# A change to a kernel

A Trainium2 kernel in raw Bass. Each change is traced through the code before it is run; then its result is given, and at the end why.

## The inputs

From the reference program:

~~~python
kernel_name = 'mk_flamingo_gated_d1_seqx_r2_9e9e82'
~~~

The reference program's inputs, by name, type and shape:

~~~text
x: float32 [32, 256, 512]
ctx_1024: float32 [32, 256, 512]
g_xattn: float32 [1]
g_ffn: float32 [1]
L0_xattn_w_q: float32 [512, 512]
L0_xattn_b_q: float32 [512]
L0_xattn_w_k: float32 [512, 512]
L0_xattn_b_k: float32 [512]
L0_xattn_w_v: float32 [512, 512]
L0_xattn_b_v: float32 [512]
L0_xattn_w_o: float32 [512, 512]
L0_xattn_b_o: float32 [512]
L0_ffn_weight: float32 [512, 512]
L0_ffn_bias: float32 [512]
~~~

## The kernel

This version passes the check below. Parts that the changes do not touch are left out, as marked.

~~~python
from contextlib import ExitStack
import concourse.bass as bass
from concourse import mybir
F32 = mybir.dt.float32
F32R = mybir.dt.float32r
BF16 = mybir.dt.bfloat16
F8 = mybir.dt.float8e4
ALU = mybir.AluOpType
ACT = mybir.ActivationFunctionType
AX = mybir.AxisListType
P = 128
HEADS = 16
LN_EPS = 1e-5
FP6_MAX = 7.5
SCALE_MIN = 1e-30
FP6_BLOCK = 32
MASKED = 1e37
GRID = 2.0 ** -6
TIE = 2.0 ** -20
SLOTS = HEADS
GROUP = 4
PT_LAG = 3
AV_HEADS = 2 * GROUP
AV_SLOTS = (11, 3)
AV_STEPS = (2, 3)
UNITS = [("cT", 0, 1), ("cT", 1, 1), ("q", 1, 2), ("dT", 0, 4), ("k", 0, 1), ("dT", 1, 4), ("f", 0, 4), ("xT", 0, 1),
         ("f", 1, 4), ("xT", 1, 1), ("o", 0, 3), ("o", 1, 3), ("q", 0, 1), ("v", 0, 1), ("k", 1, 1), ("v", 1, 1)]
LAST_O = ((1, ("dT", 0)), (4, ("dT", 1)), (4, ("o", 0)), (5, ("o", 1)), (9, ("f", 0)), (10, ("f", 1)))
BANKS = 4
PARTS = {"cT": 1, "xT": 1, "dT": 1, "q": 4, "k": 4, "v": 4, "o": 4, "f": 4}
SLOT_PARTS = (2, 4, 4, 1, 1, 5, 4, 2, 3, 4, 4, 1, 3, 3, 3, 2)
WEIGHT_SLOTS = {"k": (1, (0, 0, 0, 0)), "q": (1, (0, 0, 0, 0)), "v": (1, (6, 9, 9, 9)), "o": (1, (10, 12, 12, 13)),
                "f": (1, (13, 14, 14, 14))}
BIAS_SLOT = 1
ADD_SLOT = 14
WSCALE_SLOT = 8
ROUND_SLOT = 11
STAGES = 5
XB_SLOTS = (9, 12)
LN1_SLOT = 6
XN_SLOTS = (2, 3)
X_RING = 5
P_RING = 4
def fused_kernel(nc, x, ctx_in, g_xattn, g_ffn, w_q, b_q, w_k, b_k, w_v, b_v, w_o, b_o, w_f, b_f, out):
    B, S, D = x.shape
    T = S // P
    KC = D // P
    DK = D // HEADS
    NB = D // FP6_BLOCK
    SCALE = -float(DK) ** -0.5
    STEPS = B + STAGES - 1
    WEIGHTS = "kqvof"
    w_dram = dict(zip(WEIGHTS, (w_k, w_q, w_v, w_o, w_f)))
    STACK_DMAS = 3 * GROUP // 2
    assert T == 2 and GROUP * DK == P and KC * GROUP == HEADS
    def live(b):
        return not isinstance(b, int) or 0 <= b < B
    usual = [(u, part) for u, (kind, _, _) in enumerate(UNITS) for part in range(PARTS[kind])]
# ... lines 59 to 78 left out
    place_of = {who: n for n, who in enumerate(taken)}
    def at(i, n):
        return isinstance(i, int) and i == n
    def some(n):
        return not isinstance(n, int) or n > 0
    with ExitStack() as es:
        def sb(name, shape, dt=F32):
            return es.enter_context(nc.sbuf_tensor(name, shape, dt))
        def pb(name):
            return es.enter_context(nc.psum_tensor(name, [P, 512], F32))
        def sem(name):
            return es.enter_context(nc.semaphore(name))
        w_hi = {n: sb(f"w{n}_hi", [P, KC, D], F32R) for n in WEIGHTS}
        w_lo = {n: sb(f"w{n}_lo", [P, KC, D], F32R) for n in WEIGHTS}
        ident = sb("ident", [P, P])
        causal = sb("causal", [P, 2 * P], BF16)
        minus_half = sb("minus_half", [P, T])
# ... lines 96 to 98 left out
        bias_k = sb("bias_k", [P, KC])
        bias_v = sb("bias_v", [P, KC])
        add_o = sb("add_o", [P, D])
        add_f = sb("add_f", [P, D])
        xs_yz = sb("xs_yz", [P, X_RING + 1, T, D])
        xs, yz = xs_yz[:, :X_RING], xs_yz[:, X_RING]
        cs = sb("cs", [P, T, D])
        xn = sb("xn", [P, T, D])
        aT_hi = sb("aT_hi", [P, KC, S], F32R)
        aT_lo = sb("aT_lo", [P, KC, S], F32R)
        cT_hi = sb("cT_hi", [P, KC, S], F32R)
        cT_lo = sb("cT_lo", [P, KC, S], F32R)
        q_hi = sb("q_hi", [P, 2, S], F32R)
        q_lo = sb("q_lo", [P, 2, S], F32R)
        k_hi = sb("k_hi", [P, 2, S], F32R)
        k_lo = sb("k_lo", [P, 2, S], F32R)
        q_stack = sb("q_stack", [3 * DK, HEADS, S], F32R)
        k_stack = sb("k_stack", [3 * DK, HEADS, S], F32R)
# ... lines 117 to 123 left out
        oT_hi = sb("oT_hi", [P, KC, S], F32R)
        oT_lo = sb("oT_lo", [P, KC, S], F32R)
# ... lines 126 to 128 left out
        var1 = sb("var1", [P, T])
        rstd1 = sb("rstd1", [P, T])
# ... lines 131 to 140 left out
        raw = {"k": vs[:, :, :, :].rearrange("p n t d -> p (n t) d"), "q": x_places,
               "v": free[:, :KC * D].rearrange("p (c d) -> p c d", c=KC),
               "o": x_places, "f": xs_yz[:, X_RING - 1:].rearrange("p r t d -> p (r t) d")}
# ... lines 144 to 154 left out
        raw_in = {w: [sem(f"raw_{w}_in{n}") for n in range(2)] for w in WEIGHTS}
# ... lines 156 to 169 left out
        c_in = sem("c_in")
# ... lines 171 to 173 left out
        mo1 = sem("mo1")
        va1 = sem("va1")
        rs1 = sem("rs1")
        xn_ok = sem("xn_ok")
        xb_ok = sem("xb_ok")
        st2, mo2, va2, rs2 = sem("st2"), sem("mo2"), sem("va2"), sem("rs2")
        done = {k: sem(f"{k}_done") for k in ("xT", "cT", "dT", "q", "k", "v", "o", "f")}
        hi_ok = {k: sem(f"{k}_hi_ok") for k in ("xT", "cT", "dT", "q", "k", "oT")}
        left = {k: sem(f"{k}_left") for k in ("xT", "cT", "dT", "q", "k", "v", "o", "f")}
        s_done = sem("s_done")
        max_ok = sem("max_ok")
        p_ok = sem("p_ok")
        rden_ok = sem("rden_ok")
        div_ok = sem("div_ok")
        pT_done = sem("pT_done")
# ... lines 189 to 199 left out
        xf_ok = sem("xf_ok")
        def batch_of(t, b):
            return t[bass.ds(b, 1), :, :].rearrange("o (t p) d -> p (o t) d", p=P)
        def wide(a, n):
            return a.unsqueeze(2).to_broadcast([P, a.shape[1], n])
        def blocks(a):
            return a.rearrange("p (n w) -> p n w", w=FP6_BLOCK)
        def column(b):
            return b.rearrange("(c p) -> p c", p=P)
        def across(b):
            return b.partition_broadcast(P)
        def for_steps(step):
            for i in range(STEPS):
                step(i, i)
        def weight_chunks(i, slot):
            for n, w in enumerate(WEIGHTS):
                for c, its_slot in enumerate(WEIGHT_SLOTS[w][1]):
                    if at(i, WEIGHT_SLOTS[w][0]) and slot == its_slot:
                        yield KC * n + c, w, c
        def place(ph, lag):
            return (ph - lag) % X_RING
        def side(ph, lag):
            return (ph - lag) % 2
        def transposed_head(i, s):
            lag = 2 if s >= PT_LAG else 3
            return lag, i - lag, (s - PT_LAG) % SLOTS
        def finished(i, s, ago=1):
            n = SLOTS * i + s - ago
            for kind, half, b, part in work.get((n // SLOTS, n % SLOTS), ()):
                if part == PARTS[kind] - 1:
                    yield kind, half, b
        def bank_of(kind, half, b):
            return proj[place_of[kind, half, b] % BANKS]
        def bank_before(kind, half, b):
            n = place_of[kind, half, b] - BANKS
            return taken[n] if n >= 0 else None
        block = es.enter_context(nc.Block())
        @block.sync
        def _(sp):
            def load_weight(w):
                for n, arrived in enumerate(raw_in[w]):
                    cols = slice(n * D // 2, (n + 1) * D // 2)
                    sp.dma_start(raw[w][:, :, cols],
                                 w_dram[w][:, cols].rearrange("(c p) d -> p c d", p=P)).then_inc(arrived, 16)
            def load_first():
                load_weight("k")
                load_weight("q")
                for t, src in ((gates[:, 0:1], g_xattn), (gates[:, 1:2], g_ffn)):
                    sp.dma_start(t, across(src)).then_inc(small_in, 16)
                for t, src in ((bias_q, b_q), (bias_k, b_k), (bias_v, b_v)):
                    sp.dma_start(t[:, :], column(src), allow_slow_non_contiguous=True).then_inc(small_in, 16)
            def load_last():
                for n, arrived in enumerate(raw_in["f"]):
                    sp.dma_start(raw["f"][:, 2 * n:2 * n + 2, :],
                                 w_f[n * S:(n + 1) * S, :].rearrange("(c p) d -> p c d", p=P)).then_inc(arrived, 16)
                load_weight("v")
                for t, src in ((add_o, b_o), (add_f, b_f)):
                    sp.dma_start(t[:, :], across(src)).then_inc(added_in, 16)
                sp.wait_ge(wT_done, KC * (WEIGHTS.index("q") + 1))
                load_weight("o")
            def stack(kind, b, pair):
                dst, sources = (q_stack, (q_hi, q_lo, q_hi)) if kind == "q" else (k_stack, (k_hi, k_hi, k_lo))
                for j in range(GROUP):
                    for r, src in enumerate(sources):
                        h = 2 * GROUP * pair + j
                        sp.dma_start(dst[r * DK:(r + 1) * DK, h:h + GROUP + 1:GROUP, :].bitcast(F32),
                                     src[j * DK:(j + 1) * DK, :, :].bitcast(F32)).then_inc(
                                         stacked[kind][pair][j // 2], 16)
            def step(i, ph):
                if live(i - 2):
                    if some(n := HEADS * (i - 2)):
                        sp.wait_ge(max_ok, n)
                    sp.wait_ge(left["k"], 2 * (i - 2) + 2)
                    stack("k", i - 2, 1)
                if live(i):
                    if i == 1:
                        sp.wait_ge(xn_ok, 2)
                    elif 1 < i < X_RING:
                        sp.wait_ge(wT_done, KC * len(WEIGHTS))
                    elif i >= X_RING:
                        sp.wait_ge(out_moved, 16 * T * (i - X_RING + 1))
                    sp.dma_start(xs[:, place(ph, 0), :, :], batch_of(x, i)).then_inc(x_in, 16)
                    if some(n := 2 * i):
                        sp.wait_ge(done["cT"], n)
                    sp.dma_start(cs[:, :, :], batch_of(ctx_in, i)).then_inc(c_in, 16)
                if at(i, 0):
                    load_first()
                if at(i, 1):
                    load_last()
                if live(i - 2):
                    sp.wait_ge(left["q"], 2 * (i - 2) + 2)
                    stack("q", i - 2, 1)
                if live(i - 4):
                    for half in range(T):
                        sp.wait_ge(left["f"], 2 * (i - 4) + half + 1)
                        sp.dma_start(out[i - 4, half * P:(half + 1) * P, :], xs[:, place(ph, 4), half, :]).then_inc(
                            out_moved, 16)
                b = i - 1
                if live(b):
                    if some(b):
                        sp.wait_ge(max_ok, HEADS * (b - 1) + HEADS // 2)
                    else:
                        sp.wait_ge(left["k"], 2 * b + 1)
                    stack("k", b, 0)
                    sp.wait_ge(left["q"], 2 * b + 1)
                    stack("q", b, 0)
            for_steps(step)
            sp.wait_ge(out_moved, 16 * T * B)
        @block.gpsimd
        def _(pool):
            nc.gpsimd.memset(ident[:, :], 0.0).then_inc(consts, 1)
            nc.gpsimd.memset(causal[:, :], 0.0).then_inc(consts, 1)
            nc.gpsimd.memset(minus_half[:, :], -0.5).then_inc(consts, 1)
            pool.wait_ge(consts, 3)
            nc.gpsimd.affine_select(out=ident[:, :], in_=ident[:, :], compare_op=ALU.not_equal, fill=1.0, base=0,
                                    pattern=[[-1, P]], channel_multiplier=1).then_inc(ident_ok, 1)
            nc.gpsimd.affine_select(out=causal[:, P:], in_=causal[:, P:], compare_op=ALU.is_ge, fill=MASKED, base=0,
                                    pattern=[[-1, P]], channel_multiplier=1).then_inc(ident_ok, 1)
            def divide(b, h, sd):
                pool.wait_ge(rden_ok, HEADS * b + h + 1)
                for t, cols in enumerate((slice(0, P), slice(P, 3 * P))):
                    p = probs[:, h % P_RING, cols]
                    last = nc.gpsimd.tensor_tensor(p, p, rden[:, sd, t, h:h + 1].to_broadcast([P, (1 + t) * P]),
                                                   ALU.mult)
                last.then_inc(div_ok, 1)
            def deviation(b, t):
                pool.wait_ge(va2, 2 * b + t + 1)
                nc.gpsimd.tensor_tensor(rstd2[:, t:t + 1], var2[:, t:t + 1], minus_half[:, t:t + 1],
                                        ALU.pow).then_inc(rs2, 1)
            def scaled(b, t):
                pool.wait_ge(inv_ok, 2 * b + t + 1)
                nc.gpsimd.tensor_tensor(blocks(yz[:, t, :]), blocks(yz[:, t, :]),
                                        wide(blk_inv[:, t * NB:(t + 1) * NB], FP6_BLOCK),
                                        ALU.mult).then_inc(z_ok[t], 1)
            def dequantised(b, t):
                pool.wait_ge(ident_ok, 2)
                pool.wait_ge(y8_ok[t], b + 1)
                nc.gpsimd.tensor_tensor(blocks(yz[:, t, :]), blocks(y8[:, t, :]),
                                        wide(blk_up[:, t * NB:(t + 1) * NB], FP6_BLOCK),
                                        ALU.mult).then_inc(xd_ok, 1)
            def with_bias(b, t):
                pool.wait_ge(y_ok, 2 * b + t + 1)
                x1 = xs[:, b % X_RING, t, :]
                nc.gpsimd.tensor_tensor(x1, x1, add_f[:, :], ALU.add).then_inc(xf_ok, 1)
            def step(i, ph):
                if at(i, 1):
                    pool.wait_ge(wscale_ok, 4)
                    nc.gpsimd.tensor_tensor(blocks(wf_rows), blocks(wf_rows), wide(wblk_inv, FP6_BLOCK),
                                            ALU.mult).then_inc(wz_ok, 1)
                    pool.wait_ge(w8_ok, 1)
                    nc.gpsimd.tensor_tensor(blocks(wf_rows), blocks(w8_rows), wide(wblk_up, FP6_BLOCK),
                                            ALU.mult).then_inc(wd_ok, 1)
                for s in range(SLOTS):
                    lag, h = (2, s - 1) if s else (3, SLOTS - 1)
                    if live(i - lag):
                        divide(i - lag, h, side(ph, lag))
                    b = i - 1
                    if at(i, 1) and s == XB_SLOTS[0]:
                        pool.wait_ge(add_ok, 2)
                    if s in XB_SLOTS and live(b):
                        pool.wait_ge(xn_ok, 2 * b + 2)
                        xb = xs[:, place(ph, 1), XB_SLOTS.index(s), :]
                        nc.gpsimd.tensor_tensor(xb, xb, add_o[:, :], ALU.add).then_inc(xb_ok, 1)
                    if s == LN1_SLOT + 1 and live(i):
                        pool.wait_ge(va1, i + 1)
                        nc.gpsimd.tensor_tensor(rstd1[:, :], var1[:, :], minus_half[:, :], ALU.pow).then_inc(rs1, 1)
                    for ago, stage in ((1, deviation), (4, scaled), (7, dequantised), (9, with_bias)):
                        for kind, half, of in finished(i, s, ago):
                            if kind == "o":
                                stage(of, half)
            for_steps(step)
        @block.tensor
        def _(pe):
            pe.wait_ge(ident_ok, 1)
            def three(out, a_hi, a_lo, b_hi, b_lo, chunks=range(KC)):
                for c in chunks:
                    nc.tensor.matmul(out, a_hi(c), b_hi(c), start=c == 0, stop=False)
                    nc.tensor.matmul(out, a_hi(c), b_lo(c), start=False, stop=False)
                    last = nc.tensor.matmul(out, a_lo(c), b_hi(c), start=False, stop=c == KC - 1)
                return last
            def free_bank(kind, half, b):
                before = bank_before(kind, half, b)
                if before and before[0] == "av":
                    pe.wait_ge(olo_ok, 2 * before[2] + before[1] + 1)
                elif before and before[0] == "bias":
                    pe.wait_ge(add_ok, 1)
                elif before:
                    pe.wait_ge(left[before[0]], 2 * before[2] + before[1] + 1)
            def transpose_weight(u, w, c):
                if w == "f" and c == 0:
                    pe.wait_ge(wd_ok, 1)
                elif w != "f" and c % 2 == 0:
                    pe.wait_ge(raw_in[w][c // 2], 16)
                if u >= len(weight_ps):
                    pe.wait_ge(wlo_ok, u - len(weight_ps) + 1)
                for m in range(KC):
                    last = nc.tensor.transpose(weight_ps[u % len(weight_ps)][:, m * P:(m + 1) * P],
                                               raw[w][:, m, c * P:(c + 1) * P], ident[:, :])
                last.then_inc(wT_done, 1)
            def bias_through_o():
                pe.wait_ge(bv_lo_ok, 1)
                pe.wait_ge(wlo_ok, KC * (WEIGHTS.index("o") + 1))
                free_bank("bias", 0, 0)
                three(bank_of("bias", 0, 0)[:, :], lambda c: oT_hi[:, c, 0:P], lambda c: oT_lo[:, c, 0:P],
                      lambda c: w_hi["o"][:, c, :], lambda c: w_lo["o"][:, c, :]).then_inc(addo_done, 1)
            def scores(b, h):
                n = HEADS * b + h
                bank = s_ps[h % 2]
                if h % 8 in (0, 2):
                    pe.wait_ge(stacked["q"][h // 8][h % 8 // 2], STACK_DMAS * 16 * (b + 1))
                    pe.wait_ge(stacked["k"][h // 8][h % 8 // 2], STACK_DMAS * 16 * (b + 1))
                if some(n - 1):
                    pe.wait_ge(max_ok, n - 1)
                nc.tensor.matmul(bank[:, P:3 * P], q_stack[:, h, P:S], k_stack[:, h, :], start=True, stop=True)
                nc.tensor.matmul(bank[:, 0:P], q_stack[:, h, 0:P], k_stack[:, h, 0:P], start=True,
                                 stop=True).then_inc(s_done, 1)
            def transpose_probs(b, h):
                pe.wait_ge(div_ok, HEADS * b + h + 1)
                if some(n := 8 * b + h // 2):
                    pe.wait_ge(pT_odd if h % 2 else pT_even, n)
                for m in range(3):
                    last = nc.tensor.transpose(pT_ps[h % 2][:, m * P:(m + 1) * P],
                                               probs[:, h % P_RING, m * P:(m + 1) * P], ident[:, :])
                last.then_inc(pT_done, 1)
            def weigh_values(b, r, sd):
                pe.wait_ge(pT_even, 8 * b + 4 * r + 4)
                pe.wait_ge(pT_odd, 8 * b + 4 * r + 4)
                pe.wait_ge(left["v"], 2 * b + 2)
                free_bank("av", r, b)
                bank = bank_of("av", r, b)
# ... lines 430 to 439 left out
            def unit(kind, half, b, part):
                bank = bank_of(kind, half, b)
                if part == 0:
                    free_bank(kind, half, b)
                if part == 0 and at(b, 0) and kind in WEIGHTS:
                    pe.wait_ge(wlo_ok, KC * (WEIGHTS.index(kind) + 1))
                tok = slice(half * P, (half + 1) * P)
                if kind in ("xT", "cT", "dT"):
                    src = {"xT": xn, "cT": cs, "dT": yz}[kind]
                    if kind == "xT":
                        pe.wait_ge(xn_ok, 2 * b + half + 1)
                    elif kind == "cT":
                        pe.wait_ge(c_in, 16 * (b + 1))
                    else:
                        pe.wait_ge(xd_ok, 2 * b + half + 1)
                    for c in range(KC):
                        last = nc.tensor.transpose(bank[:, c * P:(c + 1) * P], src[:, half, c * P:(c + 1) * P],
                                                   ident[:, :])
                elif kind in ("q", "k"):
                    m = part // 2
                    hi, lo, src = (aT_hi, aT_lo, "xT") if kind == "q" else (cT_hi, cT_lo, "cT")
                    if part == 0:
                        pe.wait_ge(left[src], 2 * b + 2)
                    cols = slice((2 * half + m) * P, (2 * half + m + 1) * P)
                    last = three(bank[:, m * S:(m + 1) * S],
                                 lambda c: w_hi[kind][:, c, cols], lambda c: w_lo[kind][:, c, cols],
                                 lambda c: hi[:, c, :], lambda c: lo[:, c, :],
                                 range(part % 2 * KC // 2, (part % 2 + 1) * KC // 2))
                else:
                    hi, lo, src = {"v": (cT_hi, cT_lo, "cT"), "o": (oT_hi, oT_lo, None),
                                   "f": (aT_hi, aT_lo, "dT")}[kind]
                    if part == 0 and kind == "o":
                        pe.wait_ge(olo_ok, 2 * b + 2)
                    elif part == 0:
                        pe.wait_ge(left[src], 2 * b + half + 1)
                    last = three(bank[:, :], lambda c: hi[:, c, tok], lambda c: lo[:, c, tok],
                                 lambda c: w_hi[kind][:, c, :], lambda c: w_lo[kind][:, c, :], (part,))
                if part == PARTS[kind] - 1:
                    last.then_inc(done[kind], 1)
            def step(i, ph):
                if at(i, 2):
                    pe.wait_ge(wlo_ok, len(WEIGHTS) * KC)
                    pe.wait_ge(add_ok, 1)
                for s in range(SLOTS):
                    if live(i - 2):
                        scores(i - 2, s)
                    for r in range(2):
                        if s == AV_SLOTS[r] and live(i - AV_STEPS[r]):
                            weigh_values(i - AV_STEPS[r], r, side(ph, AV_STEPS[r]))
                    lag, b, h = transposed_head(i, s)
                    if live(b):
                        transpose_probs(b, h)
                    for kind, half, of, part in work.get((i, s), ()):
                        unit(kind, half, of, part)
                    for chunk in weight_chunks(i, s):
                        transpose_weight(*chunk)
                    if at(i, 1) and s == ADD_SLOT:
                        bias_through_o()
            for_steps(step)
        @block.scalar
        def _(act):
            def weight_hi(u, w, c):
                act.wait_ge(wT_done, u + 1)
                nc.scalar.activation(w_hi[w][:, c, :], weight_ps[u % len(weight_ps)][:, :], ACT.Copy,
                                     scale=weight_scale[w]).then_inc(whi_ok, 1)
            def gates_and_biases():
                act.wait_ge(small_in, 16 * 5)
                nc.scalar.activation(gate[:, :], gates[:, :], ACT.Tanh).then_inc(gate_ok, 1)
                nc.scalar.activation(bias_q[:, :], bias_q[:, :], ACT.Copy, scale=SCALE).then_inc(gate_ok, 1)
                nc.scalar.activation(oT_hi[:, :, 0:P], wide(bias_v[:, :], P), ACT.Copy).then_inc(bv_hi_ok, 1)
                act.wait_ge(gate_ok, 2)
            def exponentials(b, h, sd):
                n = HEADS * b + h
                act.wait_ge(max_ok, n + 1)
                for t, cols in enumerate((slice(0, P), slice(P, 3 * P))):
                    last = nc.scalar.activation(probs[:, h % P_RING, cols], probs[:, h % P_RING, cols], ACT.Exp,
                                                scale=-1.0, bias=neg_max[:, sd, t, h:h + 1],
                                                accum_out=den[:, sd, t, h:h + 1])
                last.then_inc(p_ok, 1)
            def unit(kind, half, b):
                bank = bank_of(kind, half, b)
                if kind in ("o", "f"):
                    return
                act.wait_ge(done[kind], 2 * b + half + 1)
                if kind == "v":
                    if some(n := 2 * (b - 1)):
                        act.wait_ge(av_done, n)
                    nc.scalar.activation(vs[:, side(b, 0), half, :], bank[:, :], ACT.Copy).then_inc(left["v"], 1)
                elif kind in ("q", "k"):
                    if some(n := b + half):
                        for e in range(2):
                            act.wait_ge(stacked[kind][1 - half][e], STACK_DMAS * 16 * n)
                    dst, bias = (q_hi, bias_q) if kind == "q" else (k_hi, bias_k)
                    for m in range(2):
                        last = nc.scalar.activation(dst[:, m, :], bank[:, m * S:(m + 1) * S], ACT.Identity,
                                                    bias=bias[:, 2 * half + m:2 * half + m + 1])
                    last.then_inc(hi_ok[kind], 1)
                else:
                    dst = cT_hi if kind == "cT" else aT_hi
                    if kind == "cT":
                        if some(n := 2 * b):
                            act.wait_ge(done["k"], n)
                            act.wait_ge(done["v"], n)
                    elif kind == "xT":
                        if some(n := 2 * (b - 3) + half + 1):
                            act.wait_ge(done["f"], n)
                    else:
                        act.wait_ge(done["q"], 2 * (min(b + 2, B - 1) if isinstance(b, int) else b + 2) + 2)
                    nc.scalar.activation(dst[:, :, half * P:(half + 1) * P],
                                         bank[:, :].rearrange("p (c k) -> p c k", c=KC),
                                         ACT.Copy).then_inc(hi_ok[kind], 1)
            def to_grid(b, t):
                act.wait_ge(gate_ok, 2)
                act.wait_ge(z_ok[t], b + 1)
                nc.scalar.activation(y8[:, t, :], yz[:, t, :], ACT.Copy, scale=GRID, bias=-TIE * GRID,
                                     saturate=False).then_inc(y8_ok[t], 1)
            def output_hi(b, r):
                act.wait_ge(av_done, 2 * b + r + 1)
                if some(n := 2 * b):
                    act.wait_ge(done["o"], n)
                nc.scalar.activation(oT_hi[:, 2 * r:2 * r + 2, :].rearrange("p m s -> p (m s)"),
                                     bank_of("av", r, b)[:, :],
                                     ACT.Copy).then_inc(hi_ok["oT"], 1)
            def step(i, ph):
                for s in range(SLOTS):
                    for kind, half, of in finished(i, s):
                        unit(kind, half, of)
                    for r in range(2):
                        if s == AV_SLOTS[r] + 1 and live(i - AV_STEPS[r]):
                            output_hi(i - AV_STEPS[r], r)
                    if live(i - 2):
                        exponentials(i - 2, s, side(ph, 2))
                    lag, b, h = transposed_head(i, s)
                    if live(b) and h % 2:
                        act.wait_ge(pT_done, HEADS * b + h + 1)
                        if some(n := 2 * b + h // AV_HEADS):
                            act.wait_ge(av_done, n)
                        nc.scalar.activation(probsT[:, h % AV_HEADS, :], pT_ps[1][:, 0:3 * P],
                                             ACT.Copy).then_inc(pT_odd, 1)
                    for chunk in weight_chunks(i, s - 1):
                        weight_hi(*chunk)
                    if at(i, 1) and s == BIAS_SLOT:
                        gates_and_biases()
                    if at(i, 1) and s == ROUND_SLOT:
                        act.wait_ge(wz_ok, 1)
                        nc.scalar.activation(w8_rows, wf_rows, ACT.Copy, scale=GRID, bias=-TIE * GRID,
                                             saturate=False).then_inc(w8_ok, 1)
                    for kind, half, of in finished(i, s, 6):
                        if kind == "o":
                            to_grid(of, half)
            for_steps(step)
        @block.vector
        def _(dve):
            def weight_lo(u, w, c):
                dve.wait_ge(whi_ok, u + 1)
                nc.vector.scalar_tensor_tensor(w_lo[w][:, c, :], weight_ps[u % len(weight_ps)][:, :], weight_scale[w],
                                               w_hi[w][:, c, :].bitcast(F32), ALU.mult,
                                               ALU.subtract).then_inc(wlo_ok, 1)
            def weight_scales():
                for arrived in raw_in["f"]:
                    dve.wait_ge(arrived, 16)
                nc.vector.tensor_reduce(wmax, blocks(wf_rows), AX.X, ALU.max,
                                        apply_absolute_value=True).then_inc(wscale_ok, 1)
                dve.wait_ge(wscale_ok, 1)
                nc.vector.tensor_scalar(wblk, wmax, 1.0 / FP6_MAX, SCALE_MIN, ALU.mult,
                                        ALU.max).then_inc(wscale_ok, 1)
                dve.wait_ge(wscale_ok, 2)
                nc.vector.reciprocal(wblk_inv, wblk).then_inc(wscale_ok, 1)
                nc.vector.tensor_scalar(wblk_up, wblk, 1.0 / GRID, None, ALU.mult).then_inc(wscale_ok, 1)
            def added():
                dve.wait_ge(added_in, 16 * 2)
                dve.wait_ge(addo_done, 1)
                nc.vector.scalar_tensor_tensor(add_o[:, :], add_o[:, :], gate[:, 0:1], bank_of("bias", 0, 0)[:, :], ALU.mult,
                                               ALU.add).then_inc(add_ok, 1)
                nc.vector.tensor_scalar(add_f[:, :], add_f[:, :], gate[:, 1:2], None, ALU.mult).then_inc(add_ok, 1)
            def bias_v_lo():
                dve.wait_ge(bv_hi_ok, 1)
                nc.vector.tensor_tensor(oT_lo[:, :, 0:P], wide(bias_v[:, :], P), oT_hi[:, :, 0:P].bitcast(F32),
                                        ALU.subtract).then_inc(bv_lo_ok, 1)
                dve.wait_ge(gate_ok, 2)
            def maxima(b, h, sd):
                n = HEADS * b + h
                if some(n - P_RING + 1):
                    dve.wait_ge(pT_done, n - P_RING + 1)
                dve.compute_val(n + 1)
                dve.wait_ge(ident_ok, 2)
                dve.wait_ge(s_done, n + 1)
                for t, cols in enumerate((slice(0, P), slice(P, 3 * P))):
                    last = nc.vector.tensor_tensor_reduce(
                        probs[:, h % P_RING, cols], s_ps[h % 2][:, cols], causal[:, (1 - t) * P:], 1.0, MASKED,
                        ALU.add, ALU.min, neg_max[:, sd, t, h:h + 1])
                last.then_inc(max_ok, 1)
            def moments(n, tiles, src, stats, mom, var, st, mo, va):
                for t in tiles:
                    last = nc.vector.bn_stats(stats[:, t, :], src[:, t, :])
                last.then_inc(st, 1)
                dve.wait_ge(ident_ok, 2)
                dve.wait_ge(st, n)
                for t in tiles:
                    last = nc.vector.bn_aggr(mom[:, t, :], stats[:, t, :])
                last.then_inc(mo, 1)
                dve.wait_ge(mo, n)
                nc.vector.tensor_scalar(var[:, tiles[0]:tiles[-1] + 1], mom[:, tiles[0]:tiles[-1] + 1, 1], LN_EPS, None,
                                        ALU.add).then_inc(va, 1)
            def unit(kind, half, b):
                bank = bank_of(kind, half, b)
                x1 = xs[:, b % X_RING]
                if kind in ("q", "k"):
                    dve.wait_ge(hi_ok[kind], 2 * b + half + 1)
                    hi, lo, bias = (q_hi, q_lo, bias_q) if kind == "q" else (k_hi, k_lo, bias_k)
                    for m in range(2):
                        last = nc.vector.scalar_tensor_tensor(
                            lo[:, m, :], bank[:, m * S:(m + 1) * S], bias[:, 2 * half + m:2 * half + m + 1],
                            hi[:, m, :].bitcast(F32), ALU.add, ALU.subtract)
                    last.then_inc(left[kind], 1)
                elif kind == "o":
                    dve.wait_ge(done["o"], 2 * b + half + 1)
                    dve.wait_ge(xb_ok, 2 * b + half + 1)
                    nc.vector.tensor_tensor(x1[:, half, :], bank[:, :], x1[:, half, :], ALU.add).then_inc(left["o"], 1)
                    dve.wait_ge(left["o"], 2 * b + half + 1)
                    moments(2 * b + half + 1, (half,), x1, stats2, mom2, var2, st2, mo2, va2)
                elif kind == "f":
                    dve.wait_ge(done["f"], 2 * b + half + 1)
                    dve.wait_ge(xf_ok, 2 * b + half + 1)
                    nc.vector.tensor_tensor(x1[:, half, :], bank[:, :], x1[:, half, :], ALU.add).then_inc(left["f"], 1)
                elif kind != "v":
                    dve.wait_ge(hi_ok[kind], 2 * b + half + 1)
                    hi, lo = (cT_hi, cT_lo) if kind == "cT" else (aT_hi, aT_lo)
                    tok = slice(half * P, (half + 1) * P)
                    nc.vector.tensor_tensor(lo[:, :, tok], bank[:, :].rearrange("p (c k) -> p c k", c=KC),
                                            hi[:, :, tok].bitcast(F32), ALU.subtract).then_inc(left[kind], 1)
            def reciprocals(b, h, sd):
                dve.wait_ge(p_ok, HEADS * b + h + 1)
                nc.vector.reciprocal(rden[:, sd, :, h], den[:, sd, :, h]).then_inc(rden_ok, 1)
            def output_lo(b, r):
                dve.wait_ge(hi_ok["oT"], 2 * b + r + 1)
                nc.vector.tensor_tensor(oT_lo[:, 2 * r:2 * r + 2, :].rearrange("p m s -> p (m s)"),
                                        bank_of("av", r, b)[:, :],
                                        oT_hi[:, 2 * r:2 * r + 2, :].rearrange("p m s -> p (m s)").bitcast(F32),
                                        ALU.subtract).then_inc(olo_ok, 1)
            def normalise(b, t):
                dve.wait_ge(rs2, 2 * b + t + 1)
                if some(b):
                    dve.wait_ge(done["dT"], 2 * b + t - 1)
                nc.vector.tensor_scalar(yz[:, t, :], xs[:, b % X_RING, t, :], mom2[:, t, 0:1], rstd2[:, t:t + 1],
                                        ALU.subtract, ALU.mult).then_inc(y_ok, 1)
            def block_maxima(b, t):
                dve.wait_ge(y_ok, 2 * b + t + 1)
                nc.vector.tensor_reduce(amax[:, t * NB:(t + 1) * NB], blocks(yz[:, t, :]), AX.X,
                                        ALU.max, apply_absolute_value=True).then_inc(amax_ok, 1)
            def scales(b, t):
                own = slice(t * NB, (t + 1) * NB)
                dve.wait_ge(amax_ok, 2 * b + t + 1)
                nc.vector.tensor_scalar(blk[:, own], amax[:, own], 1.0 / FP6_MAX, SCALE_MIN, ALU.mult,
                                        ALU.max).then_inc(blk_ok, 1)
                dve.wait_ge(blk_ok, 2 * b + t + 1)
                nc.vector.reciprocal(blk_inv[:, own], blk[:, own])
                nc.vector.tensor_scalar(blk_up[:, own], blk[:, own], 1.0 / GRID, None,
                                        ALU.mult).then_inc(inv_ok, 1)
            def normal_rows(b, t):
                dve.wait_ge(rs1, b + 1)
                if some(n := 2 * b):
                    dve.wait_ge(done["xT"], n)
                nc.vector.tensor_scalar(xn[:, t, :], xs[:, b % X_RING, t, :], mom1[:, t, 0:1], rstd1[:, t:t + 1],
                                        ALU.subtract, ALU.mult).then_inc(xn_ok, 1)
            def step(i, ph):
                for s in range(SLOTS):
                    if live(i - 2):
                        maxima(i - 2, s, side(ph, 2))
                    lag, h = (2, s - 1) if s else (3, SLOTS - 1)
                    if live(i - lag):
                        reciprocals(i - lag, h, side(ph, lag))
                    if s in XN_SLOTS and i > 1 and live(i - 1):
                        normal_rows(i - 1, XN_SLOTS.index(s))
                    lag, b, h = transposed_head(i, s)
                    if live(b) and h % 2 == 0:
                        dve.wait_ge(pT_done, HEADS * b + h + 1)
                        if some(n := 2 * b + h // AV_HEADS):
                            dve.wait_ge(av_done, n)
                        nc.vector.tensor_copy(probsT[:, h % AV_HEADS, :], pT_ps[0][:, 0:3 * P]).then_inc(pT_even, 1)
                    for ago, stage in ((4, scales), (3, block_maxima), (2, normalise)):
                        for kind, half, of in finished(i, s, ago):
                            if kind == "o":
                                stage(of, half)
                    for kind, half, of in finished(i, s):
                        unit(kind, half, of)
                    for r in range(2):
                        if s == AV_SLOTS[r] + 1 and live(i - AV_STEPS[r]):
                            output_lo(i - AV_STEPS[r], r)
                    for chunk in weight_chunks(i, s - 1):
                        weight_lo(*chunk)
                    if at(i, 1) and s == ADD_SLOT - 1:
                        bias_v_lo()
                    if at(i, 1) and s == WSCALE_SLOT:
                        weight_scales()
                    if at(i, 1) and s == ADD_SLOT + 1:
                        added()
                    if s == LN1_SLOT and live(i):
                        dve.wait_ge(x_in, 16 * (i + 1))
                        moments(i + 1, (0, 1), xs[:, place(ph, 0)], stats1, mom1, var1, st1, mo1, va1)
                    if i == 0 and s == SLOTS - 1:
                        for t in range(T):
                            normal_rows(0, t)
            for_steps(step)
_INS = ["x", "ctx_1024", "g_xattn", "g_ffn", "L0_xattn_w_q", "L0_xattn_b_q", "L0_xattn_w_k", "L0_xattn_b_k",
        "L0_xattn_w_v", "L0_xattn_b_v", "L0_xattn_w_o", "L0_xattn_b_o", "L0_ffn_weight", "L0_ffn_bias"]
def kernel(**inputs):
# ... lines 747 to 752 left out
    for name in _INS:
        a = _np.ascontiguousarray(inputs[name])
        arrays[f"in_{name}"] = a
        args.append(nc.dram_tensor(f"in_{name}", a.shape, _mybir.dt.from_np(a.dtype), kind="ExternalInput").ap())
    out = nc.dram_tensor("out", inputs["x"].shape, F32, kind="ExternalOutput").ap()
# ... lines 758 to 761 left out
~~~

## The check

Each version is built for the chip and then run in the instruction-level simulator with its race detector on. The run must end, and the outputs must be finite and agree with the reference within bounds. A version can fail by a data race, a semaphore race, a deadlock, NaN or inf, wrong values, a read of memory that it has not written, or a refusal by the build. The simulator fills memory that was never written with NaN and refuses most reads of bytes that still belong to an earlier tile.

## Change 1, to the kernel above

~~~diff
--- before.py
+++ after.py
@@ -23,12 +23,12 @@
 AV_HEADS = 2 * GROUP
 AV_SLOTS = (11, 3)
 AV_STEPS = (2, 3)
-UNITS = [("cT", 0, 1), ("cT", 1, 1), ("q", 1, 2), ("dT", 0, 4), ("k", 0, 1), ("dT", 1, 4), ("f", 0, 4), ("xT", 0, 1),
+UNITS = [("q", 1, 2), ("dT", 0, 4), ("k", 0, 1), ("dT", 1, 4), ("f", 0, 4), ("xT", 0, 1),
          ("f", 1, 4), ("xT", 1, 1), ("o", 0, 3), ("o", 1, 3), ("q", 0, 1), ("v", 0, 1), ("k", 1, 1), ("v", 1, 1)]
 LAST_O = ((1, ("dT", 0)), (4, ("dT", 1)), (4, ("o", 0)), (5, ("o", 1)), (9, ("f", 0)), (10, ("f", 1)))
 BANKS = 4
-PARTS = {"cT": 1, "xT": 1, "dT": 1, "q": 4, "k": 4, "v": 4, "o": 4, "f": 4}
-SLOT_PARTS = (2, 4, 4, 1, 1, 5, 4, 2, 3, 4, 4, 1, 3, 3, 3, 2)
+PARTS = {"xT": 1, "dT": 1, "q": 4, "k": 4, "v": 4, "o": 4, "f": 4}
+SLOT_PARTS = (3, 3, 3, 1, 3, 4, 4, 3, 3, 3, 3, 1, 3, 3, 3, 1)
 WEIGHT_SLOTS = {"k": (1, (0, 0, 0, 0)), "q": (1, (0, 0, 0, 0)), "v": (1, (6, 9, 9, 9)), "o": (1, (10, 12, 12, 13)),
                 "f": (1, (13, 14, 14, 14))}
 BIAS_SLOT = 1
@@ -36,9 +36,13 @@
 WSCALE_SLOT = 8
 ROUND_SLOT = 11
 STAGES = 5
-XB_SLOTS = (9, 12)
-LN1_SLOT = 6
-XN_SLOTS = (2, 3)
+XB_SLOTS = (5, 6)
+LN1_SLOT = SLOTS - 1
+XN_SLOTS = (1, 3)
+QUAD = 32
+TURN_SLOTS = (5, 9)
+C_HI_SLOTS = (6, 10)
+C_LO_SLOTS = (7, 12)
 X_RING = 5
 P_RING = 4
 def fused_kernel(nc, x, ctx_in, g_xattn, g_ffn, w_q, b_q, w_k, b_k, w_v, b_v, w_o, b_o, w_f, b_f, out):
@@ -47,6 +51,7 @@
     KC = D // P
     DK = D // HEADS
     NB = D // FP6_BLOCK
+    NQ = P // QUAD
     SCALE = -float(DK) ** -0.5
     STEPS = B + STAGES - 1
     WEIGHTS = "kqvof"
@@ -102,12 +107,13 @@
         add_f = sb("add_f", [P, D])
         xs_yz = sb("xs_yz", [P, X_RING + 1, T, D])
         xs, yz = xs_yz[:, :X_RING], xs_yz[:, X_RING]
-        cs = sb("cs", [P, T, D])
+        c_quads = sb("c_quads", [P, T * NQ, P])
+        cols = sb("cols", [P, T, KC, P])
         xn = sb("xn", [P, T, D])
         aT_hi = sb("aT_hi", [P, KC, S], F32R)
         aT_lo = sb("aT_lo", [P, KC, S], F32R)
-        cT_hi = sb("cT_hi", [P, KC, S], F32R)
-        cT_lo = sb("cT_lo", [P, KC, S], F32R)
+        cT_hi = sb("cT_hi", [P, 2, KC, S], F32R)
+        cT_lo = sb("cT_lo", [P, 2, KC, S], F32R)
         q_hi = sb("q_hi", [P, 2, S], F32R)
         q_lo = sb("q_lo", [P, 2, S], F32R)
         k_hi = sb("k_hi", [P, 2, S], F32R)
@@ -177,9 +183,12 @@
         xn_ok = sem("xn_ok")
         xb_ok = sem("xb_ok")
         st2, mo2, va2, rs2 = sem("st2"), sem("mo2"), sem("va2"), sem("rs2")
-        done = {k: sem(f"{k}_done") for k in ("xT", "cT", "dT", "q", "k", "v", "o", "f")}
-        hi_ok = {k: sem(f"{k}_hi_ok") for k in ("xT", "cT", "dT", "q", "k", "oT")}
-        left = {k: sem(f"{k}_left") for k in ("xT", "cT", "dT", "q", "k", "v", "o", "f")}
+        turned = sem("turned")
+        chi_ok = sem("chi_ok")
+        clo_ok = sem("clo_ok")
+        done = {k: sem(f"{k}_done") for k in ("xT", "dT", "q", "k", "v", "o", "f")}
+        hi_ok = {k: sem(f"{k}_hi_ok") for k in ("xT", "dT", "q", "k", "oT")}
+        left = {k: sem(f"{k}_left") for k in ("xT", "dT", "q", "k", "v", "o", "f")}
         s_done = sem("s_done")
         max_ok = sem("max_ok")
         p_ok = sem("p_ok")
@@ -257,6 +266,11 @@
                     sp.dma_start(t[:, :], across(src)).then_inc(added_in, 16)
                 sp.wait_ge(wT_done, KC * (WEIGHTS.index("q") + 1))
                 load_weight("o")
+            def context(b):
+                for g in range(NQ):
+                    sp.dma_start(c_quads[g * QUAD:(g + 1) * QUAD, :, :],
+                                 ctx_in[b, :, g * P:(g + 1) * P].rearrange("(n l) d -> l n d", l=QUAD)).then_inc(
+                                     c_in, 16)
             def stack(kind, b, pair):
                 dst, sources = (q_stack, (q_hi, q_lo, q_hi)) if kind == "q" else (k_stack, (k_hi, k_hi, k_lo))
                 for j in range(GROUP):
@@ -278,10 +292,12 @@
                         sp.wait_ge(wT_done, KC * len(WEIGHTS))
                     elif i >= X_RING:
                         sp.wait_ge(out_moved, 16 * T * (i - X_RING + 1))
+                    if at(i, 0):
+                        context(0)
                     sp.dma_start(xs[:, place(ph, 0), :, :], batch_of(x, i)).then_inc(x_in, 16)
-                    if some(n := 2 * i):
-                        sp.wait_ge(done["cT"], n)
-                    sp.dma_start(cs[:, :, :], batch_of(ctx_in, i)).then_inc(c_in, 16)
+                    if i:
+                        sp.wait_ge(turned, 2 * i)
+                        context(i)
                 if at(i, 0):
                     load_first()
                 if at(i, 1):
@@ -341,6 +357,11 @@
                 pool.wait_ge(y_ok, 2 * b + t + 1)
                 x1 = xs[:, b % X_RING, t, :]
                 nc.gpsimd.tensor_tensor(x1, x1, add_f[:, :], ALU.add).then_inc(xf_ok, 1)
+            def context_lo(b, t):
+                pool.wait_ge(chi_ok, 2 * b + t + 1)
+                tok = slice(t * P, (t + 1) * P)
+                nc.gpsimd.tensor_tensor(cT_lo[:, b % 2, :, tok], cols[:, t, :, :], cT_hi[:, b % 2, :, tok].bitcast(F32),
+                                        ALU.subtract).then_inc(clo_ok, 1)
             def step(i, ph):
                 if at(i, 1):
                     pool.wait_ge(wscale_ok, 4)
@@ -360,10 +381,12 @@
                         pool.wait_ge(xn_ok, 2 * b + 2)
                         xb = xs[:, place(ph, 1), XB_SLOTS.index(s), :]
                         nc.gpsimd.tensor_tensor(xb, xb, add_o[:, :], ALU.add).then_inc(xb_ok, 1)
-                    if s == LN1_SLOT + 1 and live(i):
-                        pool.wait_ge(va1, i + 1)
+                    if s in C_LO_SLOTS and live(i):
+                        context_lo(i, C_LO_SLOTS.index(s))
+                    if s == (LN1_SLOT + 1) % SLOTS and live(i - 1):
+                        pool.wait_ge(va1, i)
                         nc.gpsimd.tensor_tensor(rstd1[:, :], var1[:, :], minus_half[:, :], ALU.pow).then_inc(rs1, 1)
-                    for ago, stage in ((1, deviation), (4, scaled), (7, dequantised), (9, with_bias)):
+                    for ago, stage in ((1, deviation), (4, scaled), (7, dequantised), (8, with_bias)):
                         for kind, half, of in finished(i, s, ago):
                             if kind == "o":
                                 stage(of, half)
@@ -388,13 +411,17 @@
             def transpose_weight(u, w, c):
                 if w == "f" and c == 0:
                     pe.wait_ge(wd_ok, 1)
-                elif w != "f" and c % 2 == 0:
+                elif w in "kv" and c == 0:
+                    for arrived in raw_in[w]:
+                        pe.wait_ge(arrived, 16)
+                elif w in "qo" and c % 2 == 0:
                     pe.wait_ge(raw_in[w][c // 2], 16)
                 if u >= len(weight_ps):
                     pe.wait_ge(wlo_ok, u - len(weight_ps) + 1)
+                cols = slice(c, D, KC) if w in "kv" else slice(c * P, (c + 1) * P)
                 for m in range(KC):
                     last = nc.tensor.transpose(weight_ps[u % len(weight_ps)][:, m * P:(m + 1) * P],
-                                               raw[w][:, m, c * P:(c + 1) * P], ident[:, :])
+                                               raw[w][:, m, cols], ident[:, :])
                 last.then_inc(wT_done, 1)
             def bias_through_o():
                 pe.wait_ge(bv_lo_ok, 1)
@@ -444,12 +471,10 @@
                 if part == 0 and at(b, 0) and kind in WEIGHTS:
                     pe.wait_ge(wlo_ok, KC * (WEIGHTS.index(kind) + 1))
                 tok = slice(half * P, (half + 1) * P)
-                if kind in ("xT", "cT", "dT"):
-                    src = {"xT": xn, "cT": cs, "dT": yz}[kind]
+                if kind in ("xT", "dT"):
+                    src = {"xT": xn, "dT": yz}[kind]
                     if kind == "xT":
                         pe.wait_ge(xn_ok, 2 * b + half + 1)
-                    elif kind == "cT":
-                        pe.wait_ge(c_in, 16 * (b + 1))
                     else:
                         pe.wait_ge(xd_ok, 2 * b + half + 1)
                     for c in range(KC):
@@ -457,21 +482,21 @@
                                                    ident[:, :])
                 elif kind in ("q", "k"):
                     m = part // 2
-                    hi, lo, src = (aT_hi, aT_lo, "xT") if kind == "q" else (cT_hi, cT_lo, "cT")
+                    hi, lo = (aT_hi, aT_lo) if kind == "q" else (cT_hi[:, b % 2], cT_lo[:, b % 2])
                     if part == 0:
-                        pe.wait_ge(left[src], 2 * b + 2)
+                        pe.wait_ge(left["xT"] if kind == "q" else clo_ok, 2 * b + 2)
                     cols = slice((2 * half + m) * P, (2 * half + m + 1) * P)
                     last = three(bank[:, m * S:(m + 1) * S],
                                  lambda c: w_hi[kind][:, c, cols], lambda c: w_lo[kind][:, c, cols],
                                  lambda c: hi[:, c, :], lambda c: lo[:, c, :],
                                  range(part % 2 * KC // 2, (part % 2 + 1) * KC // 2))
                 else:
-                    hi, lo, src = {"v": (cT_hi, cT_lo, "cT"), "o": (oT_hi, oT_lo, None),
-                                   "f": (aT_hi, aT_lo, "dT")}[kind]
+                    hi, lo, ready = {"v": (cT_hi[:, b % 2], cT_lo[:, b % 2], clo_ok), "o": (oT_hi, oT_lo, None),
+                                     "f": (aT_hi, aT_lo, left["dT"])}[kind]
                     if part == 0 and kind == "o":
                         pe.wait_ge(olo_ok, 2 * b + 2)
                     elif part == 0:
-                        pe.wait_ge(left[src], 2 * b + half + 1)
+                        pe.wait_ge(ready, 2 * b + half + 1)
                     last = three(bank[:, :], lambda c: hi[:, c, tok], lambda c: lo[:, c, tok],
                                  lambda c: w_hi[kind][:, c, :], lambda c: w_lo[kind][:, c, :], (part,))
                 if part == PARTS[kind] - 1:
@@ -535,19 +560,21 @@
                                                     bias=bias[:, 2 * half + m:2 * half + m + 1])
                     last.then_inc(hi_ok[kind], 1)
                 else:
-                    dst = cT_hi if kind == "cT" else aT_hi
-                    if kind == "cT":
-                        if some(n := 2 * b):
-                            act.wait_ge(done["k"], n)
-                            act.wait_ge(done["v"], n)
-                    elif kind == "xT":
+                    if kind == "xT":
                         if some(n := 2 * (b - 3) + half + 1):
                             act.wait_ge(done["f"], n)
                     else:
                         act.wait_ge(done["q"], 2 * (min(b + 2, B - 1) if isinstance(b, int) else b + 2) + 2)
-                    nc.scalar.activation(dst[:, :, half * P:(half + 1) * P],
+                    nc.scalar.activation(aT_hi[:, :, half * P:(half + 1) * P],
                                          bank[:, :].rearrange("p (c k) -> p c k", c=KC),
                                          ACT.Copy).then_inc(hi_ok[kind], 1)
+            def context_hi(b, t):
+                act.wait_ge(turned, 2 * b + t + 1)
+                if some(n := 2 * (b - 1)):
+                    act.wait_ge(done["k"], n)
+                    act.wait_ge(done["v"], n)
+                nc.scalar.activation(cT_hi[:, b % 2, :, t * P:(t + 1) * P], cols[:, t, :, :],
+                                     ACT.Copy).then_inc(chi_ok, 1)
             def to_grid(b, t):
                 act.wait_ge(gate_ok, 2)
                 act.wait_ge(z_ok[t], b + 1)
@@ -576,6 +603,8 @@
                             act.wait_ge(av_done, n)
                         nc.scalar.activation(probsT[:, h % AV_HEADS, :], pT_ps[1][:, 0:3 * P],
                                              ACT.Copy).then_inc(pT_odd, 1)
+                    if s in C_HI_SLOTS and live(i):
+                        context_hi(i, C_HI_SLOTS.index(s))
                     for chunk in weight_chunks(i, s - 1):
                         weight_hi(*chunk)
                     if at(i, 1) and s == BIAS_SLOT:
@@ -664,10 +693,9 @@
                     nc.vector.tensor_tensor(x1[:, half, :], bank[:, :], x1[:, half, :], ALU.add).then_inc(left["f"], 1)
                 elif kind != "v":
                     dve.wait_ge(hi_ok[kind], 2 * b + half + 1)
-                    hi, lo = (cT_hi, cT_lo) if kind == "cT" else (aT_hi, aT_lo)
                     tok = slice(half * P, (half + 1) * P)
-                    nc.vector.tensor_tensor(lo[:, :, tok], bank[:, :].rearrange("p (c k) -> p c k", c=KC),
-                                            hi[:, :, tok].bitcast(F32), ALU.subtract).then_inc(left[kind], 1)
+                    nc.vector.tensor_tensor(aT_lo[:, :, tok], bank[:, :].rearrange("p (c k) -> p c k", c=KC),
+                                            aT_hi[:, :, tok].bitcast(F32), ALU.subtract).then_inc(left[kind], 1)
             def reciprocals(b, h, sd):
                 dve.wait_ge(p_ok, HEADS * b + h + 1)
                 nc.vector.reciprocal(rden[:, sd, :, h], den[:, sd, :, h]).then_inc(rden_ok, 1)
@@ -696,6 +724,13 @@
                 nc.vector.reciprocal(blk_inv[:, own], blk[:, own])
                 nc.vector.tensor_scalar(blk_up[:, own], blk[:, own], 1.0 / GRID, None,
                                         ALU.mult).then_inc(inv_ok, 1)
+            def turn(b, t):
+                dve.wait_ge(c_in, 16 * NQ * (b + 1))
+                if some(b):
+                    dve.wait_ge(clo_ok, 2 * (b - 1) + t + 1)
+                nc.vector.transpose(cols[:, t, :, :].rearrange("p c (n l) -> p n c l", l=QUAD),
+                                    c_quads[:, t * NQ:(t + 1) * NQ, :].rearrange("p n (e c) -> p n c e",
+                                                                                c=KC)).then_inc(turned, 1)
             def normal_rows(b, t):
                 dve.wait_ge(rs1, b + 1)
                 if some(n := 2 * b):
@@ -734,6 +769,8 @@
                         weight_scales()
                     if at(i, 1) and s == ADD_SLOT + 1:
                         added()
+                    if s in TURN_SLOTS and live(i):
+                        turn(i, TURN_SLOTS.index(s))
                     if s == LN1_SLOT and live(i):
                         dve.wait_ge(x_in, 16 * (i + 1))
                         moments(i + 1, (0, 1), xs[:, place(ph, 0)], stats1, mom1, var1, st1, mo1, va1)
~~~

### Trace

1. The hunks in the diff's order.
 - `UNITS`, `PARTS`: both `cT` units go; the PE no longer transposes the context through PSUM. `SLOT_PARTS` is redrawn.
 - `XB_SLOTS` (9,12) to (5,6); `LN1_SLOT` 6 to `SLOTS - 1`; `XN_SLOTS` (2,3) to (1,3); new `QUAD`, `TURN_SLOTS`, `C_HI_SLOTS`, `C_LO_SLOTS`; `NQ` = 4.
 - SBUF: `cs` becomes `c_quads` and `cols`; `cT_hi`/`cT_lo` gain a parity dim.
 - Semaphores: `turned`, `chi_ok`, `clo_ok` new; `cT` entries leave `done`, `hi_ok`, `left`.
 - SP: `context(b)`, four DMAs on `c_in`; reuse waits on `turned`.
 - Pool: `context_lo`; the `rstd1` power moves to slot `(LN1_SLOT + 1) % SLOTS` for `i - 1`; `with_bias` ago 9 to 8.
 - PE: `transpose_weight` reads strided columns for k and v; k/v operands and waits change.
 - Act: `context_hi`; the `cT` branch goes.
 - DVE: `turn`; the `cT` branch goes.

2. Unit parts. Does `SLOT_PARTS` still cover the work? New sum: 3+3+3+1+3+4+4+3+3+3+3+1+3+3+3+1 = 44. Units: q, k, v, o, f are two halves of 4 parts, 40; xT and dT two each, 4. Total 44; the old sum, 46, was larger by the two `cT` parts. The scheduling lines 59 to 78 are left out, so the placement is not derived here.

3. Context layout. `T` = 2, `KC` = 4, D = 512. DMA g writes `c_quads[32g+l, n, d'] = ctx[32n+l, 128g+d']`, n in 0..7. `turn` views d' as `(e c)` with c of 4, so each 32x32 block is (l, e). The transposed block puts e on partitions: `cols[32g+e, t, c, 32n+l]` holds feature 128g+4e+c = 4p+c. Do the k and v weights match? `cols = slice(c, D, KC) if w in "kv"` puts feature 4p+c on partition p of chunk c. They do. The Trainium skill gives the Vector transpose as 32x32 blocks only, SBUF to SBUF, which is what these views supply. Each last dim is 32.

4. `raw_in` for k and v. Strided columns of chunk 0 reach both halves of D, and the code now waits on both: `for arrived in raw_in[w]: pe.wait_ge(arrived, 16)` at c == 0. Chunks 1 to 3 follow on the same queue. Weights q and o keep the half-by-half wait, and f keeps `wd_ok`. Closed.

5. `c_in`, `turned`. `turn(b)` waits `16 * NQ * (b + 1)` = 64 for b = 0, 128 for b = 1. SP issues context 1 only after `sp.wait_ge(turned, 2 * i)` = 2, so all four first loads have landed and been read; the counts cannot mix. First reads of `c_quads`: all 128 partitions come from four DMAs of 32. `cols` is written by `turn` before `context_hi` reads it behind `turned`.

6. Reuse of `cols` and `cT`. `turn(b, t)` waits `clo_ok` 2(b-1)+t+1, and Pool's `context_lo` waited `chi_ok`, so both readers of `cols[:, t]` are done. `cT_hi[:, b % 2]` is rewritten after `done["k"]` and `done["v"]` reach 2(b-1), that is, batches through b-2. Pool writes `cT_lo` after `chi_ok` and inherits that order. PE's k waits `clo_ok` 2b+2, v 2b+half+1. No race shows. All of `context_lo`'s operands are in SBUF, as Pool needs.

7. SBUF growth is 12 KiB: `cols` 4, `cT_hi` and `cT_lo` 4 more each, and `c_quads` equals `cs`. Several buffers are declared in left-out lines, so the total cannot be formed.

8. First LayerNorm at step 0. DVE, at i = 0, s = `LN1_SLOT` = 15, runs `moments(i + 1, (0, 1), ...)`, ending with `va1` = 1. Straight after, at the same slot, the untouched lines run: `if i == 0 and s == SLOTS - 1:` then `normal_rows(0, t)`, which begins `dve.wait_ge(rs1, b + 1)`, so DVE needs `rs1` >= 1. Who increments `rs1`, and when?

9. Pool is the only printed incrementer: `if s == (LN1_SLOT + 1) % SLOTS and live(i - 1)`. The slot is 16 % 16 = 0. At i = 0, `live(-1)` is false, so nothing is issued during step 0. The first issue is i = 1, s = 0, with `pool.wait_ge(va1, 1)`, already met. In the version before, `LN1_SLOT + 1` = 7 with `live(i)` issued it inside step 0.

10. What stands in front of Pool's step 1, slot 0? `step` opens with `if at(i, 1): pool.wait_ge(wscale_ok, 4)`, ahead of `for s in range(SLOTS)`. So Pool must see `wscale_ok` = 4 before it can reach the power instruction.

11. Who raises `wscale_ok`? `weight_scales` on DVE, four increments, called only `if at(i, 1) and s == WSCALE_SLOT`, slot 8 of step 1. DVE is held at step 0, slot 15, on `rs1`, and its stream is in order. DVE waits for Pool; Pool waits for a later DVE instruction. The cycle is closed: `rs1` stays 0, `wscale_ok` stays 0.

12. Could another path break it? `weight_scales` also waits `raw_in["f"]`, loaded by `load_last` on SP at step 1 after `sp.wait_ge(xn_ok, 2)`; `xn_ok` comes only from the same held `normal_rows(0, t)`. This second chain also depends on the blocked DVE. The other engines have no printed increment of either semaphore. Does Pool reach that point? In step 0 its new work is `context_lo` at slots 7 and 12; DVE turns at 5 and 9, Act copies at 6 and 10, all before DVE's slot 15. So both sides arrive and stop.

13. Remaining places. For b >= 1 the move would be consistent: the power for batch i-1 is at step i slot 0, and DVE's `normal_rows(i - 1, ...)` follows at slots 1 and 3 under `i > 1`. Only batch 0 keeps the old call site. `XB_SLOTS` (5,6) follow `xn_ok` 2b+2. At step 1, Pool's slot 5 would also wait on nothing new except `if at(i, 1) and s == XB_SLOTS[0]: pool.wait_ge(add_ok, 2)`. `add_ok` comes at DVE's slot 15 of step 1; that wait now precedes Pool's `context_lo(1, 0)` at slot 7. DVE's step 1 `turn` calls at slots 5 and 9 need `clo_ok` of batch 0 only, so no second cycle is seen there.

14. Weighing. The data layout, the waits on context buffers and the k/v weight permutation hold on the printed lines. The cycle of steps 8 to 11 depends only on program order of two queues and on unconditional waits, so it is met on every schedule, at the start of step 1, before any output is stored. Left-out lines can only matter for space or unit placement. The forecast is a run that stops with DVE on `rs1` and Pool on `wscale_ok`.

Verdict before the run: it deadlocks (chance of passing: 3 in 100).

### Result

The version deadlocked.

~~~text
DeadlockException: Deadlock detected!
simulate(): machine quiescent with 43 timeline(s) still parked — deadlock:
  core 0 I-17123: parked on SemWait { wait: SyncWait { sync_type: semaphore, id: 115, ant_name: Some("wT_done"), wait_mode: sem_ge_imm, wait_value: Some(5), wait_reg: None }, receive_overhead_ns: 8 }
  core 0 I-21305: parked on SemWait { wait: SyncWait { sync_type: semaphore, id: 140, ant_name: Some("rs1"), wait_mode: sem_ge_imm, wait_value: Some(1), wait_reg: None }, receive_overhead_ns: 7 }
[cut]
~~~

## Trying a fix

Steps 8 to 11 found it: `rs1` at 1 is DVE's wait in `normal_rows(0, 0)`. `wT_done` at 5 fits Act's `weight_hi` with u = 4, likely stalled behind DVE's missing `weight_lo`. The message is cut. Batch 0's power must precede Pool's `wscale_ok` wait.

~~~diff
--- before.py
+++ after.py
@@ -364,4 +364,7 @@
                                         ALU.subtract).then_inc(clo_ok, 1)
             def step(i, ph):
+                if live(i - 1):
+                    pool.wait_ge(va1, i)
+                    nc.gpsimd.tensor_tensor(rstd1[:, :], var1[:, :], minus_half[:, :], ALU.pow).then_inc(rs1, 1)
                 if at(i, 1):
                     pool.wait_ge(wscale_ok, 4)
@@ -384,7 +387,4 @@
                     if s in C_LO_SLOTS and live(i):
                         context_lo(i, C_LO_SLOTS.index(s))
-                    if s == (LN1_SLOT + 1) % SLOTS and live(i - 1):
-                        pool.wait_ge(va1, i)
-                        nc.gpsimd.tensor_tensor(rstd1[:, :], var1[:, :], minus_half[:, :], ALU.pow).then_inc(rs1, 1)
                     for ago, stage in ((1, deviation), (4, scaled), (7, dequantised), (8, with_bias)):
                         for kind, half, of in finished(i, s, ago):
~~~

At step 1 Pool now needs only `va1` = 1, which DVE raises at step 0, slot 15, before its `rs1` wait; `xn_ok`, `load_last` and `weight_scales` can follow. In later steps the power precedes `divide(i - 3, 15, ...)`, whose `rden_ok` DVE raises after that `va1`, so no new cycle is seen. The counts stay the same. The main risk is a fault hidden until now, in the unit placement or bank order of the left-out lines. Chance of passing: 80 in 100.

The patched version passed the check.

The pass confirms that the cycle is gone and that no second fault shows on the patched version, which was not run on a chip. The patch cures the fault. It adds no wait; the power now stands ahead of `divide` at slot 0, whose `rden_ok` comes later on DVE than `va1`. It gives up the tie to `LN1_SLOT`. The reading of the `wT_done` wait rests on left-out lines, as "likely" says.

## Why change 1 failed

The Trainium skill's page "PSUM — Partial Sum Buffer" gives the queues of ScalarE, VectorE and GpSimdE as strict FIFO. So a wait is never met when an increment that it cannot do without stands behind that wait itself, or behind another wait that can only be met after it.

In the kernel before, `live(i)` and slot 7 issued batch 0's power inside step 0, ahead of Pool's one-time wait at the head of step 1. A chip would hang too, since the semaphore waits can never be met (not run).

The trace in hindsight. Steps 8 to 11 decided it, and they hold; step 12 adds that `weight_scales` would lack `raw_in["f"]` as well, since `load_last` waits for the same held DVE. Steps 2 and 7 left the placement and the space total open because of left-out lines. The patched version's pass settles both as far as the check goes, along with the context layout and waits of steps 3 to 6 and the second cycle that step 13 looked for at Pool's `add_ok` wait.

To carry over. When a producer is moved later in its queue, check each of its consumers, a special call for the first batch included, and check each wait that the producer now stands behind: one of them, a one-time wait included, may need the consumer that is now held.
